# A change to a kernel

A Trainium2 kernel in raw Bass. Each change is traced through the code before it is run; then its result is given, and at the end why.

## The inputs

The reference program's inputs, by name, type and shape:

~~~text
x: float32 [4, 256, 512]
ctx_4096: float32 [4, 1601, 512]
L0_xattn_Wq: float32 [512, 512]
L0_xattn_Wk: float32 [512, 128]
L0_xattn_Wv: float32 [512, 128]
L0_xattn_Wo: float32 [512, 512]
L0_ffn_gate_w: float32 [16, 512]
L0_ffn_u: float32 [896, 512]
L0_ffn_g: float32 [896, 512]
L0_ffn_d: float32 [512, 896]
~~~

## The kernel

This version passes the check below. Parts that the changes do not touch are left out, as marked.

~~~python
from contextlib import ExitStack
import concourse.bass as bass
from concourse import mybir
F32 = mybir.dt.float32
F32R = mybir.dt.float32r
U32 = mybir.dt.uint32
ACT = mybir.ActivationFunctionType
ALU = mybir.AluOpType
AX = mybir.AxisListType
P = 128
B, S, D = 4, 256, 512
SK = 1601
C = D // P
HEADS, KV, HD = 32, 8, 16
REP = HEADS // KV
QC = REP * S
TILES = (SK + P - 1) // P
LAST = SK - (TILES - 1) * P
GROUPS = B * KV
NQ = QC // P
PIECES = 4
PIECE = 402
STARTS = [min(i * (PIECE - 2), SK - PIECE) for i in range(PIECES)]
UNITS = NQ * PIECES
PAIRS = UNITS // 2
FOUR = 4
E, INTER = 16, 56
F = E * INTER
# ... lines 29 to 32 left out
KROWS = 3 * HD
SROWS = KROWS + 2
HALF = QC // 2
ROWS = 64
KB = 1024
# ... lines 38 to 43 left out
AT_EARLY_END = AT_WORK + 23 * KB
AT_RES = AT_WORK + 17 * KB
AT_XN = AT_RES + 16 * KB
AT_WT = AT_XN + 32 * KB
# ... lines 48 to 57 left out
def k_base(nc):
    return (nc.sbuf_base + 63) // 64 * 64
def product(pe, out, lhsT, rhs, chunks, first=True, last=True, between=None):
    steps = [(p, q, c) for p, q in PARTS for c in chunks]
    for i, (p, q, c) in enumerate(steps):
        mm = pe.matmul(out, lhsT(p, c), rhs(q, c), start=first and i == 0,
# ... lines 64 to 67 left out
def project(nc, k):
    base = [k_base(nc) + AT_EARLY_END]
    def sb(name, shape, dt):
# ... lines 71 to 73 left out
        t = nc.alloc_sbuf_tensor_at(name, shape, dt, offset=base[0])
        base[0] += (size + 63) // 64 * 64
        return t
    def sem(name):
        return k.sem(name)
    wraw = sb("wraw", [P, C, D + 2 * P], F32)
    w = [sb(f"w{n}", [P, C, D + 2 * P], F32R) for n in ("hi", "lo")]
    tok = [sb(f"tok{i}", [P, 4, D], F32) for i in range(2)]
    tokT = [[k.at(f"tokT{n}{i}", [P, C, 4 * P], AT_TURNED + 8 * KB * (2 * i + j), F32R)
             for j, n in enumerate(("hi", "lo"))] for i in range(2)]
    out = [[sb(f"out{n}{i}", [P, 4 * P], F32R) for n in ("hi", "lo")] for i in range(2)]
    vT = k.at("vT", [P, 4 * P], AT_WO - 2 * KB)
# ... lines 86 to 89 left out
    assert base[0] - k_base(nc) <= AT_EXPAND
    band = [k.at(f"band{i}", [2 * E, F], AT_TURNED + 32 * KB + 4 * KB * i) for i in range(2)]
# ... lines 92 to 112 left out
    stored = [sem(f"stored{i}") for i in range(2)]
# ... lines 114 to 119 left out
    QU = 8
    X_TILES = B * S // P
# ... lines 122 to 134 left out
    def product_no(b, r):
        return 0 if is_first(b, r) else QU + 4 * b + r
    def x_tile(u, j):
        return 4 * (u + 1) + j
    def q_no(u, m):
        return 1 + 4 * u + m
    def sync(sp):
        def load_x(u):
            if u == 1:
                sp.wait_ge(turned, 4)
            sp.dma_start(tok[1 - u][:], x_tok[512 * u:512 * u + 512, :].rearrange("(t p) d -> p t d", p=P)
                         ).then_inc(tok_loaded[1 - u], 16)
        def load(b, r):
            if isinstance(b, int) and b == 0 and r < 2:
                if r == 1:
                    sp.wait_ge(turned, x_tile(1, 0))
            elif r < 2:
                sp.wait_ge(turned, first_tile(b - 1, r + 2) + tiles(r + 2))
            else:
                sp.wait_ge(turned, X_TILES + TILES * b + 4 * (r - 1))
            src = k.ctx[bass.ds(b, 1), 512 * r:512 * r + P * (tiles(r) - 1) + rows(r), :]
            sp.dma_start(tok[r % 2][0:rows(r), 0:tiles(r), :],
                         src.rearrange("o (t p) d -> p (o t) d", p=rows(r))).then_inc(tok_loaded[r % 2], 16)
# ... lines 158 to 174 stand in the diff
        load_weights(0, k.wv, D + P, D + 2 * P)
        load_weights(1, k.wk, D, D + P)
        load_x(0)
        load_weights(2, k.wq, 0, D)
        load_x(1)
        store_k(0, 0)
        load(0, 1)
        store_q(0)
        load(0, 2)
        store_q(1)
        load(0, 3)
        def batch(b):
            for r in range(4):
                load(b, r)
                if r < 3:
                    store_k(b - 1, r + 1)
            store_k(b, 0)
# ... lines 192 to 198 stand in the diff
        for raw, w_dram in ((k.g_raw, k.g), (k.u_raw, k.u)):
            sp.dma_start(raw[:], w_dram.rearrange("(m p) d -> p m d", p=P)).then_inc(k.gu_loaded, 16)
        for r in range(1, 4):
            store_k(B - 1, r)
    def gpsimd(pool):
        nc.gpsimd.memset(k.ident[:], 0.0).then_inc(id_zero, 1)
        pool.wait_ge(id_zero, 1)
        nc.gpsimd.affine_select(out=k.ident[:], in_=k.ident[:], compare_op=ALU.not_equal, fill=1.0, base=0,
                                pattern=[[-1, P]], channel_multiplier=1).then_inc(id_ready, 1)
        for i, (lo, hi) in enumerate(((D + P, D + 2 * P), (D, D + P), (0, D))):
            pool.wait_ge(w_loaded[i], 16)
            nc.gpsimd.tensor_copy(w[0][:, :, lo:hi], wraw[:, :, lo:hi]).then_inc(w_hi_done, 1)
            pool.wait_ge(w_hi_done, i + 1)
            nc.gpsimd.tensor_tensor(w[1][:, :, lo:hi], wraw[:, :, lo:hi], w[0][:, :, lo:hi].bitcast(F32),
                                    ALU.subtract).then_inc(w_ready, 1)
        pool.wait_ge(w_ready, 3)
        for i in range(2):
            k.fix_rows(pool, i)
        nc.gpsimd.memset(k.expand[:].bitcast(F32), 0.0).then_inc(consts, 1)
        nc.gpsimd.iota(k.expert_no[:], [[1, E]], base=0, channel_multiplier=0,
                       allow_small_or_imprecise_dtypes=True).then_inc(consts, 1)
# ... lines 220 to 222 left out
        for i in range(2):
            nc.gpsimd.affine_select(out=band[i][:], in_=band[i][:], compare_op=ALU.is_ge, fill=0.0,
                                    base=INTER * E * i, pattern=[[1, F]], channel_multiplier=-INTER
                                    ).then_inc(consts, 1)
            pool.wait_ge(consts, 5 + 2 * i)
            nc.gpsimd.affine_select(out=band[i][:], in_=band[i][:], compare_op=ALU.is_ge, fill=0.0,
                                    base=INTER - 1 - INTER * E * i, pattern=[[-1, F]], channel_multiplier=INTER
# ... lines 230 to 232 left out
    def tensor(pe):
        early = iter(range(UNITS))
        def row():
# ... lines 236 to 274 left out
        def unit(b, r, then, between=None):
# ... lines 276 to 280 left out
            product(pe, vt_bank[:, 0:cols], lambda p, c: w[p][:, c, D + P:D + 2 * P],
# ... lines 282 to 288 left out
            product(pe, kq_bank[r % 2][:, 0:cols], lambda p, c: w[p][:, c, D:D + P],
# ... lines 290 to 305 left out
        with pe.Fori(1, B - 1) as b:
            for r in range(4):
                unit(b, r, following(b, r))
        for r in range(4):
            unit(B - 1, r, following(B - 1, r) if r < 3 else None, row)
        for _ in range(UNITS):
            row()
    def scalar(act):
        act.sem_inc(v_free, 1)
        def turn_part(slot, j, t, np_, bank):
            act.wait_ge(turned, t + 1)
            src = turn_bank[bank].rearrange("p (c n) -> p c n", c=C)[:, :, 0:np_]
            nc.scalar.activation(tokT[slot][0][:, :, P * j:P * j + np_], src, ACT.Copy).then_inc(turn_hi, 1)
        def turn_x(u, some):
            if u == 1:
                act.wait_ge(kq_ready, 1)
            for j in some:
                turn_part(1 - u, j, x_tile(u, j), P, x_tile(u, j) % 3)
        def turn_ctx(b, r, some):
            if isinstance(b, int) and (b, r) == (0, 1):
                act.wait_ge(kq_ready, q_no(1, 0))
            elif some[0] == 0 and not is_first(b, r):
                act.wait_ge(kq_ready, QU + 4 * b + r - 1)
            for j in some[:tiles(r)]:
                turn_part(r % 2, j, first_tile(b, r) + j, rows(r), bank_no(r, j))
        def q_of(u, turn_next):
            for m in range(C):
# ... lines 333 to 339 stand in the diff
        def unit(b, r, then):
            if then:
                turn_ctx(*then, FIRST_TILES)
            n, np_ = tiles(r), rows(r)
            cols = P * (n - 1) + np_
            act.wait_ge(vt_ready, 4 * b + r + 1)
            nc.scalar.activation(vT[:, 0:cols], vt_bank[:, 0:cols], ACT.Copy).then_inc(vt_copied, 1)
            if is_first(b, r):
                turn_x(0, FIRST_TILES)
            if then and then[1] < 3:
# ... lines 350 to 356 stand in the diff
            act.wait_ge(v_ready, 4 * b + r + 1)
            dst = k.v[0:np_, bass.ds(2 * b, 2), 4 * r:4 * r + n, :].rearrange("p h t d -> p t h d")
            src = v_bank[0:np_, 0:P * n].rearrange("p (t h d) -> p t h d", t=n, h=2)
            nc.scalar.activation(dst, src, ACT.Copy).then_inc(v_free, 1)
        def std_of(u):
            act.wait_ge(var_ready, 4 * (u + 1))
            nc.scalar.activation(std[:, 4 * u:4 * u + 4], mean_var[:, 4 * u:4 * u + 4, 1], ACT.Sqrt,
                                 bias=k.eps[:]).then_inc(std_ready, 1)
        act.wait_ge(eps_ready, 1)
        turn_ctx(0, 0, range(4))
        std_of(0)
        unit(0, 0, None)
        std_of(1)
        q_of(0, lambda some: turn_x(1, some))
        q_of(1, lambda some: turn_ctx(0, 1, some))
        for r in range(1, 4):
            unit(0, r, following(0, r))
        with act.Fori(1, B - 1) as b:
            for r in range(4):
                unit(b, r, following(b, r))
        for r in range(4):
            unit(B - 1, r, following(B - 1, r) if r < 3 else None)
    def vector(dve):
        dve.sem_inc(k.rows_free, 3)
        def turn_part(slot, j, t, np_, bank):
            dve.wait_ge(turn_hi, t + 1)
            src = turn_bank[bank].rearrange("p (c n) -> p c n", c=C)[:, :, 0:np_]
            hi, lo = (tokT[slot][p][:, :, P * j:P * j + np_] for p in range(2))
            nc.vector.tensor_tensor(lo, src, hi.bitcast(F32), ALU.subtract).then_inc(turn_lo, 1)
        early = iter(range(UNITS))
        def row():
# ... lines 388 to 426 left out
                                        rstd[:, 4 * u + j:4 * u + j + 1], ALU.subtract, ALU.mult
                                        ).then_inc(ln_done, 1)
        def turn_x(u, some):
            for j in some:
                turn_part(1 - u, j, x_tile(u, j), P, x_tile(u, j) % 3)
        turn_ctx(0, 0, range(4))
        normalise(0)
        turn_x(0, FIRST_TILES)
        unit(0, 0, None)
        turn_x(0, LAST_TILE)
        normalise(1)
        q_of(0, lambda some: turn_x(1, some))
        q_of(1, lambda some: turn_ctx(0, 1, some))
        for r in range(1, 4):
            unit(0, r, following(0, r))
        with dve.Fori(1, B - 1) as b:
            for r in range(4):
                unit(b, r, following(b, r))
        for r in range(4):
            unit(B - 1, r, following(B - 1, r) if r < 3 else None, row)
# ... lines 447 to 453 stand in the diff
    def sb(name, shape, dt):
        size = 4
        for n in shape[1:]:
            size *= n
        t = nc.alloc_sbuf_tensor_at(name, shape, dt, offset=base[0])
        base[0] += (size + 63) // 64 * 64
        return t
    def sem(name):
        return k.sem(name)
    ks, qs = [None] * FOUR, [None] * FOUR
    def operands(i):
        ks[i] = sb(f"ks{i}", [P, SK], F32R)
        qs[i] = sb(f"qs{i}", [P, HALF], F32R)
    operands(0)
    piece_max = [sb(f"piece_max{i}", [P, UNITS], F32) for i in range(2)]
    neg_max = [sb(f"neg_max{i}", [P, NQ], F32) for i in range(2)]
    max_hi = [sb(f"max_hi{i}", [NQ, P], F32R) for i in range(2)]
    max_lo = [sb(f"max_lo{i}", [NQ, P], F32R) for i in range(2)]
    operands(1)
    assert base[0] - k_base(nc) <= AT_EARLY_END
    operands(2)
    assert base[0] - k_base(nc) <= AT_XN
    base[0] = k_base(nc) + AT_XN
    operands(3)
    base[0] = k_base(nc) + AT_PROBS
    vg = [sb(f"vg{i}", [P, TILES, 2 * HD], F32) for i in range(2)]
# ... lines 480 to 485 stand in the diff
    tick = sb("tick", [P, 1], F32)
    assert base[0] - k_base(nc) <= AT_GATE
    d_raw = k.at("d_raw", [P, C, F], AT_WO_PARTS)
    gate_raw = k.at("gate_raw", [E, D], AT_GATE_RAW)
    early_bank = [k.bank[:, i, :] for i in (3, 0, 1, 2)]
    score_bank = [k.bank[:, i, :] for i in range(3)]
    pv_bank = k.bank[:, 3, 0:S]
    row_bank = [k.bank[:, 4 + 2 * i:6 + 2 * i, :] for i in range(2)]
    fixed_rows = sem("fixed_rows")
    loaded = [sem(f"qk_loaded{i}") for i in range(FOUR)]
    max_loaded = [sem(f"max_loaded{i}") for i in range(FOUR)]
    rows_ready = sem("rows_ready")
    rows_free = sem("rows_free")
    max_ready = sem("max_ready")
    max_split = sem("max_split")
    scores_ready = sem("scores_ready")
    probs_ready = sem("probs_ready")
    v_ready = sem("vg_ready")
    pv_done = sem("pv_done")
# ... lines 505 to 510 stand in the diff
    att_ready = sem("att_ready")
    att_hi, att_lo = sem("att_hi"), sem("att_lo")
    d_loaded, gate_loaded, wo_loaded = sem("d_loaded"), sem("gate_loaded"), sem("wo_loaded")
    turned = sem("w_turned")
    copied = [sem(f"w_copied{i}") for i in range(2)]
    gate_lo = sem("gate_lo")
# ... lines 517 to 524 stand in the diff
    ONE_BANK = 8 + 8 + 6
    def keys(t):
        return P if t < TILES - 1 else LAST
    def units(part):
        return range(PAIRS * part // TILES, PAIRS * (part + 1) // TILES)
    def row_steps(g, i, t, last):
        ahead, part = divmod(t + AHEAD - TILES, TILES)
        g, i = g + 1 + ahead, i + 1 + ahead
        steps = []
        for u in units(part):
            if u == 3 and not (last and i > FOUR):
                steps.append((g - 1, i - 1, "max"))
            if not (last and i >= FOUR):
                steps.append((g, i, u))
        return steps
    def index(g, step, last=False):
        if step == "max":
            return UNITS + (PAIRS + 1) * g + (3 if not last else 0)
        return UNITS + (PAIRS + 1) * (g - 1) + step + (step >= 3)
    def early_bank_of(step):
        return early_bank[0 if step < ONE_BANK else 1 + (step - ONE_BANK) % 3]
    def first_rows(do):
        for part in range(AHEAD - TILES):
            for u in units(part):
# ... lines 549 to 575 left out
    def stage1_done(engine):
        engine.wait_ge(k.v_done, k.all_v)
        engine.wait_ge(k.v_free, k.all_v + 1)
        engine.wait_ge(k.kq_lo, k.all_kq)
        for i in range(2):
            engine.wait_ge(k.stored[i], k.all_stored)
    def fix_rows(pool, i):
        for low in (32, 96):
            nc.gpsimd.memset(ks[i][low:low + 32, :].bitcast(F32), 1.0).then_inc(fixed_rows, 1)
        pool.wait_ge(fixed_rows, 2 * (i + 1))
    def gpsimd(pool):
        stage1_done(pool)
        pool.wait_ge(k.consts, CONSTS)
        for i in range(2, FOUR):
            fix_rows(pool, i)
        for i in range(2):
            nc.gpsimd.memset(vg[i][:, :, HD:], 1.0).then_inc(fixed_rows, 1)
        for p in range(2):
            nc.gpsimd.memset(k.gateT[p][:, :, E:].bitcast(F32), 0.0).then_inc(fixed_rows, 1)
        def copy(h, i):
            for rows, t0, t1 in ((P, 0, TILES - 1), (LAST, TILES - 1, TILES)):
                src = k.v[0:rows, bass.ds(h + i // FOUR, 1), t0:t1, HD * (i % FOUR):HD * (i % FOUR + 1)]
                nc.gpsimd.tensor_copy(vg[i % 2][0:rows, t0:t1, 0:HD],
                                      src.rearrange("p o t d -> p (o t) d")).then_inc(v_ready, 1)
        def after():
            nc.gpsimd.tensor_tensor(tick[:], k.eps[:], k.eps[:], ALU.add)
# ... lines 602 to 607 stand in the diff
            pool.wait_ge(att_ready, h + 2)
            nc.gpsimd.tensor_copy(here[0], att[:]).then_inc(att_hi, 1)
            pool.wait_ge(att_hi, h + 1)
            after()
            nc.gpsimd.tensor_tensor(here[1], att[:], here[0].bitcast(F32), ALU.subtract).then_inc(att_lo, 1)
        pool.sem_inc(att_ready, 1)
        pool.sem_inc(att_lo, 1)
        copy(0, 0)
        copy(0, 1)
        pool.wait_ge(wo_loaded, 16)
        for i in range(2):
            pool.wait_ge(copied[i], (3 * FC + 1 - i) // 2)
        nc.gpsimd.tensor_copy(k.wo_part[0][:], k.wo_raw[:]).then_inc(wo_hi, 1)
        pool.wait_ge(wo_hi, 1)
        nc.gpsimd.tensor_tensor(k.wo_part[1][:], k.wo_raw[:], k.wo_part[0][:].bitcast(F32), ALU.subtract
                                ).then_inc(wo_lo, 1)
        def copy_next(h, i):
            pool.wait_ge(pv_done, TILES * (FOUR * h + i + 1))
            copy(h, i + 2)
        for i in range(FOUR):
            copy_next(0, i)
        with pool.Fori(1, TURNS - 1) as h:
            for i in range(FOUR):
                copy_next(h, i)
                if i == 2:
                    divide(h - 1)
        for i in range(FOUR - 2):
            copy_next(TURNS - 1, i)
        divide(TURNS - 2)
        divide(TURNS - 1)
    def load(sp, h, i):
# ... lines 639 to 684 stand in the diff
                sp.dma_start(inv[:, c, :], src).then_inc(inv_loaded, 16)
        stage1_done(sp)
        sp.dma_start(d_raw[:], k.d.rearrange("(c p) f -> p c f", p=P)).then_inc(d_loaded, 16)
        sp.dma_start(gate_raw[:], k.gate_w).then_inc(gate_loaded, 16)
        load(sp, 0, 2)
        load(sp, 0, 3)
        sp.dma_start(k.wo_raw[:], k.wo.rearrange("(c p) n -> p c n", p=P)).then_inc(wo_loaded, 16)
        put_max(0, 0)
        def group(h, i, first):
# ... lines 694 to 699 stand in the diff
        for i in range(FOUR):
            group(0, i, True)
        load_sums(0)
        with sp.Fori(1, TURNS - 1) as h:
            for i in range(FOUR):
                group(h, i, False)
            load_sums(h)
# ... lines 707 to 712 stand in the diff
                sp.wait_ge(scores_ready, 2 * TILES * (GROUPS - 1) + 1)
# ... lines 714 to 719 stand in the diff
        if step < ONE_BANK:
            pe.wait_ge(rows_free, step + 3)
        else:
            pe.wait_ge(rows_free, step + 1)
        if step == 0:
            pe.wait_ge(loaded[0], LOADS)
        j, piece, half = piece_of(step)
        rows = slice(ROWS * half, ROWS * half + KROWS)
        pe.matmul(early_bank_of(step)[:, 0:PIECE], qs[0][rows, P * j:P * (j + 1)],
                  ks[0][rows, STARTS[piece]:STARTS[piece] + PIECE], start=True, stop=True).then_inc(rows_ready, 1)
    def rows_step_pe(pe, g, i, step, last=False):
        bank = row_bank[index(i, step, last) % 2]
        if step == "max":
            pe.wait_ge(max_ready, g + 1)
        pe.wait_ge(rows_free, index(g, step, last) + 2)
        if step == "max":
            pe.transpose(bank[0:NQ, 0, 0:P], neg_max[i % 2][:], k.ident[:]).then_inc(rows_ready, 1)
            return
        if step == 0:
            pe.wait_ge(loaded[i % FOUR], LOADS * (g // FOUR + 1) if isinstance(g, int)
                       else LOADS // FOUR * (g - i % FOUR) + LOADS)
        for half in range(2):
            j, piece, half = piece_of(2 * step + half)
            rows = slice(ROWS * half, ROWS * half + KROWS)
            mm = pe.matmul(bank[:, half, 0:PIECE], qs[i % FOUR][rows, P * j:P * (j + 1)],
                           ks[i % FOUR][rows, STARTS[piece]:STARTS[piece] + PIECE], start=True, stop=True)
        mm.then_inc(rows_ready, 1)
    def tensor(pe):
        def rows_step(g, i, step, last=False):
# ... lines 749 to 755 stand in the diff
                    pe.wait_ge(probs_ready, HALVES * h + n - 1)
                elif n >= 3:
                    pe.wait_ge(probs_ready, HALVES * h + n - 2)
                pe.matmul(score_bank[n % HALVES % 3][0:keys(t), :],
                          ks[i % FOUR][ROWS * half:ROWS * half + SROWS, P * t:P * t + keys(t)],
                          qs[i % FOUR][ROWS * half:ROWS * half + SROWS, :], start=True, stop=True
                          ).then_inc(scores_ready, 1)
        def p_v(h, i, t):
            g, s = FOUR * h + i, TILES * i + t
            pe.wait_ge(probs_ready, 2 * (TILES * g + t + 1))
            if t == 0:
                pe.wait_ge(v_ready, 2 * (g + 1))
                pe.wait_ge(pv_free, g + 1)
            for j in range(REP):
                mm = pe.matmul(pv_bank[32 * j:32 * (j + 1), :], vg[i % 2][0:keys(t), t, :],
                               probs[s % FOUR][0:keys(t), S * j:S * (j + 1)],
                               start=t == 0, stop=t == TILES - 1)
            mm.then_inc(pv_done, 1)
        def slot(h, i, t, last):
            scores(h, i, t)
            steps = row_steps(FOUR * h + i, i, t, last)
# ... lines 777 to 779 left out
        def turn_weights(n):
            for at, loaded_sem, count in ((0, k.gu_loaded, 32), (2 * FC, d_loaded, 16), (3 * FC, gate_loaded, 16)):
                if n == at:
# ... lines 783 to 795 left out
        pe.wait_ge(k.kq_lo, k.all_kq)
        pe.wait_ge(k.v_free, k.all_v + 1)
# ... lines 798 to 808 left out
        with pe.Fori(0, TURNS - 1) as h:
            for i, t in turn_slots(False):
                slot(h, i, t, False)
        for i, t in turn_slots(True):
            slot(TURNS - 1, i, t, True)
        p_v(TURNS - 1, FOUR - 1, TILES - 1)
    def scalar(act):
        act.sem_inc(pv_free, 1)
        for i in range(2):
            act.sem_inc(pv_moved[i], MOVES)
# ... lines 819 to 823 left out
        def exponential(h, i, t):
            s = TILES * i + t
            for half in range(2):
                n = 2 * s + half
                act.wait_ge(scores_ready, HALVES * h + n + 1)
                nc.scalar.activation(probs[s % FOUR][0:keys(t), HALF * half:HALF * (half + 1)],
                                     score_bank[n % HALVES % 3][0:keys(t), :], ACT.Exp, scale=HD ** -0.5
                                     ).then_inc(probs_ready, 1)
        def take_pv(h, i):
            g = FOUR * h + i
            act.wait_ge(pv_done, TILES * (g + 1))
            act.wait_ge(pv_moved[i % 2], MOVES * (2 * h + i // 2 + 1))
            nc.scalar.activation(pv[i % 2][:], pv_bank, ACT.Copy).then_inc(pv_free, 1)
        exponential(0, 0, 0)
        with act.Fori(0, TURNS - 1) as h:
# ... lines 839 to 842 left out
        for i, t in turn_slots(True):
            exponential(TURNS - 1, i, t)
            if t == 0:
                take_pv(TURNS - 1, i - 1)
        take_pv(TURNS - 1, FOUR - 1)
    def invert(dve, turns):
        dve.wait_ge(sums_loaded, 16 * turns + 16)
        nc.vector.reciprocal(inv_sums[:], sums[:]).then_inc(inv_ready, 1)
# ... lines 851 to 854 left out
    def early_step_dve(dve, step):
        dve.wait_ge(rows_ready, step + 1)
        j, piece, half = piece_of(step)
        at = (NQ // 2 * half + j) * PIECES + piece
        nc.vector.tensor_reduce(piece_max[0][:, at:at + 1], early_bank_of(step)[:, 0:PIECE], AX.X, ALU.max
# ... lines 860 to 862 left out
    def rows_step_dve(dve, g, i, step, last=False):
        bank, n = row_bank[index(i, step, last) % 2], index(g, step, last)
        dve.wait_ge(rows_ready, n + 1)
        if step == "max":
            nc.vector.tensor_copy(max_hi[i % 2][:], bank[0:NQ, 0, 0:P]).then_inc(max_split, 1)
            dve.wait_ge(max_split, g + 1)
            nc.vector.tensor_tensor(max_lo[i % 2][:], bank[0:NQ, 0, 0:P], max_hi[i % 2][:].bitcast(F32),
# ... lines 870 to 876 left out
    def vector(dve):
# ... lines 878 to 880 left out
        def copy_weights(n):
            src = turned_bank(n).rearrange("p (c n) -> p c n", c=C)
            if n % 2:
                dve.wait_ge(turned, n + 1)
                nc.vector.tensor_copy(turned_home(n), src).then_inc(copied[1], 1)
        def row_and_weights(g, i, step):
            n = next(weights, None)
            if n is not None:
                copy_weights(n)
            rows_step(g, i, step)
        dve.wait_ge(k.v_done, k.all_v)
        dve.wait_ge(k.consts, CONSTS)
        first_rows(row_and_weights)
        for n in weights:
            copy_weights(n)
        n = W_UNITS - 1
        assert n % 2
        dve.wait_ge(copied[1], W_UNITS // 2)
        nc.vector.tensor_tensor(k.gateT[1][:, :, 0:E], turned_bank(n).rearrange("p (c n) -> p c n", c=C),
                                k.gateT[0][:, :, 0:E].bitcast(F32), ALU.subtract).then_inc(gate_lo, 1)
        stage1_done(dve)
        nc.vector.memset(sums[:], 1.0).then_inc(sums_loaded, 16)
        for g, ii, step in row_steps(0, 0, 0, False):
            rows_step(g, ii, step)
        with dve.Fori(0, TURNS - 1) as h:
# ... lines 906 to 923 stand in the diff
    k.att_lo, k.wo_lo, k.w_lo, k.pv_free, k.pv_moved = att_lo, wo_lo, w_lo, pv_free, pv_moved
    k.row_pieces = rows_free, index(GROUPS - 1, PAIRS - 1) + 1 + 3
    k.all_moved = MOVES * (2 * TURNS + 1)
    k.load, k.fix_rows, k.rows_free = load, fix_rows, rows_free
    k.early_step_pe, k.early_step_dve = early_step_pe, early_step_dve
    k.invert_last = lambda dve: invert(dve, TURNS)
    return Programs(sync, gpsimd, tensor, scalar, vector)
def mix(nc, k):
    def sem(name):
        return k.sem(name)
    T = S // P
    NT = B * T
    room = {"small": AT_WO, "more": AT_GATE_RAW}
    def tiny(name, shape, dt=F32, where="small"):
        size = 4
        for n in shape[1:]:
            size *= n
        t = k.at(name, shape, room[where], dt)
        room[where] += (size + 63) // 64 * 64
        return t
    xn = [tiny(f"xn{t}", [P, D]) for t in range(2)]
# ... lines 945 to 951 left out
    w1, w2, w = (tiny(f"w_{n}", [P, NT, E], where="more") for n in ("first", "second", "both"))
    wparts = tiny("wparts", [P, NT, 2 * E], where="more")
    assert room["small"] <= AT_TURNED and room["more"] <= AT_EXPAND
    ltT = k.at("ltT", [E, B * S], AT_ATT)
    wo_bank = [k.bank[:, i, :] for i in range(T)]
    turn_bank = [k.bank[:, 2 + i, :] for i in range(2)]
    lt_bank = [k.bank[:, 4 + i, 0:S] for i in range(2)]
# ... lines 959 to 977 left out
    def gpsimd(pool):
        pool.wait_ge(k.att_lo, GROUPS // FOUR + 1)
        nc.gpsimd.memset(k.wT[:].bitcast(F32), 0.0).then_inc(wt_zero, 1)
    def tensor(pe):
        def project_out(t):
# ... lines 983 to 987 left out
            product(pe, wo_bank[t % 2], lambda p, c: k.att[p][:, C * b + c, col:col + P],
                    lambda p, c: k.wo_part[p][:, c, :], range(C)).then_inc(wo_ready, 1)
        def turn(t):
            pe.wait_ge(xn_ready, t + 1)
            if t == 1:
                pe.wait_ge(k.pv_free, GROUPS + 1)
# ... lines 994 to 999 left out
        def logits_of(b):
# ... lines 1001 to 1005 left out
            product(pe, lt_bank[b % 2], lambda p, c: k.gateT[p][:, c, :],
                    lambda p, c: k.xnT[p][:, c, S * b:S * (b + 1)], range(C)).then_inc(lt_ready, 1)
# ... lines 1008 to 1016 left out
        logits_of(B - 1)
        for b in range(B):
# ... lines 1019 to 1029 left out
    def scalar(act):
# ... lines 1031 to 1034 left out
        for t in range(NT):
# ... lines 1036 to 1042 left out
            if b >= 0 and t % T == T - 1:
                act.wait_ge(lt_ready, b + 1)
                nc.scalar.activation(ltT[:, S * b:S * (b + 1)], lt_bank[b % 2][0:E, :], ACT.Copy
                                     ).then_inc(lt_copied, 1)
        b = B - 1
        act.wait_ge(lt_ready, b + 1)
        nc.scalar.activation(ltT[:, S * b:S * (b + 1)], lt_bank[b % 2][0:E, :], ACT.Copy).then_inc(lt_copied, 1)
# ... lines 1050 to 1056 left out
    def vector(dve):
# ... lines 1058 to 1077 left out
        def split(t):
            if t == 0:
                for i in range(2):
                    dve.wait_ge(k.pv_moved[i], k.all_moved)
            dve.wait_ge(turn_hi, t + 1)
            hi, lo = (k.xnT[p][:, :, P * t:P * (t + 1)] for p in range(2))
            V.tensor_tensor(lo, turn_bank[t % 2].rearrange("p (c n) -> p c n", c=C), hi.bitcast(F32),
# ... lines 1085 to 1101 left out
        def over(column):
            return column.broadcast_to([P, NT, E])
# ... lines 1104 to 1113 left out
        mark(V.tensor_tensor(prob[:], exps[:], over(inv_total[:].unsqueeze(2)), ALU.mult))
# ... lines 1115 to 1125 left out
        mark(V.tensor_tensor(share[:], top[:, :, 0:2], inv_two[:].unsqueeze(2).broadcast_to([P, NT, 2]), ALU.mult))
        numbers = k.expert_no[:].unsqueeze(1).broadcast_to([P, NT, E])
        for dst, n in ((w1, 0), (w2, 1)):
            mark(V.tensor_tensor(dst[:], numbers, over(at_f[:, :, n:n + 1]), ALU.is_equal))
        marked()
        for dst, n in ((w1, 0), (w2, 1)):
            mark(V.tensor_tensor(dst[:], dst[:], over(share[:, :, n:n + 1]), ALU.mult))
# ... lines 1133 to 1140 left out
def experts(nc, k):
    def sem(name):
        return k.sem(name)
    T = S // P
    h = [k.at(f"h_{n}", [P, FC, S], AT_ATT + 7 * KB * i, F32R) for i, n in enumerate(("hi", "lo"))]
    work = AT_ATT + 14 * KB
    BANK = (0, 1, 0, 1, 0, 1, 2)
    tanh = [k.at(f"tanh{i}", [P, S], work + KB * i) for i in range(3)]
    gated = k.at("gated", [P, S], work + 3 * KB)
    gated_up = k.at("gated_up", [P, S], work + 4 * KB)
    full = [k.at(f"h_full{i}", [P, S], work + KB * (5 + i)) for i in range(3)]
    gu_bank = [k.bank[:, i, :] for i in range(3)]
    share_bank = [k.bank[:, 3 + i, 0:S] for i in range(3)]
# ... lines 1154 to 1164 left out
    stored = sem("y_stored")
    def turn_slots():
        return [divmod(s, FC) for s in range(2, FC + 2)]
    def sync(sp):
        y = k.y.rearrange("b (t p) d -> p b t d", p=P)
        with sp.Fori(0, B) as b:
            sp.wait_ge(y_ready, T * (b + 1))
            sp.dma_start(y[:, bass.ds(b, 1)].rearrange("p o t d -> p (o t) d"),
                         k.res[:, bass.ds(T * b, T), :]).then_inc(stored, 16)
        sp.wait_ge(stored, 16 * B)
    def gate_up(pe, b, m):
        for i, w in enumerate((k.gT, k.uT)):
            product(pe, gu_bank[BANK[m]][:, S * i:S * (i + 1)], lambda p, c: w[p][:, c, P * m:P * (m + 1)],
                    lambda p, c: k.xnT[p][:, c, bass.ds(S * b, S)], range(C))
    def tensor(pe):
        def first(b, m):
# ... lines 1181 to 1184 left out
            pe.matmul(share_bank[BANK[m]], k.expand[:, P * m:P * (m + 1)], k.wT[:, bass.ds(S * b, S)],
                      start=True, stop=True).then_inc(gu_ready, 1)
        def second(b, m):
# ... lines 1188 to 1190 left out
            for t in range(T):
                mm = product(pe, down_bank[t], lambda p, c: h[p][:, c, P * t:P * (t + 1)],
                             lambda p, c: k.dT[p][:, c, :], [m], first=m == 0, last=m == FC - 1)
# ... lines 1194 to 1197 left out
        first(0, 0)
        first(0, 1)
        with pe.Fori(0, B - 1) as b:
            for i, m in turn_slots():
                first(b + i, m)
                second(b, FC * i + m - 2)
        for i, m in turn_slots():
            if i == 0:
                first(B - 1, m)
            second(B - 1, FC * i + m - 2)
    def scalar(act):
        def gate(b, m):
            act.wait_ge(gu_ready, FC * b + m + 1)
            nc.scalar.activation(tanh[BANK[m]][:], gu_bank[BANK[m]][:, 0:S], ACT.Tanh, scale=0.5
# ... lines 1212 to 1218 left out
        with act.Fori(0, B - 1) as b:
# ... lines 1220 to 1222 left out
        for m in range(2, FC):
            gate(B - 1, m)
            hi_part(B - 1, m - 1)
        hi_part(B - 1, FC - 1)
    def vector(dve):
        dve.sem_inc(down_free, 1)
        V = nc.vector
        def gate(b, m):
            n, i = FC * b + m, BANK[m]
            dve.wait_ge(tanh_ready, n + 1)
            V.scalar_tensor_tensor(gated[:], tanh[i][:], 1.0, gu_bank[i][:, 0:S], ALU.add, ALU.mult
                                   ).then_inc(gated_ready, 1)
            dve.wait_ge(gated_ready, n + 1)
            V.tensor_tensor(gated_up[:], gu_bank[i][:, S:2 * S], gated[:], ALU.mult).then_inc(up_ready, 1)
# ... lines 1237 to 1242 left out
        def output(b):
            dve.wait_ge(down_ready, b + 1)
            for t in range(T):
                res = k.res[:, bass.ds(T * b + t, 1), :].rearrange("p o d -> p (o d)")
# ... lines 1247 to 1252 left out
        with dve.Fori(0, B - 1) as b:
# ... lines 1254 to 1257 left out
        for m in range(2, FC):
            gate(B - 1, m)
            lo_part(B - 1, m - 1)
        lo_part(B - 1, FC - 1)
        output(B - 1)
    k.gate_up = gate_up
    return Programs(sync, None, tensor, scalar, vector)
def build(nc, x, ctx_4096, wq, wk, wv, wo, gate_w, u, g, d, y):
    with ExitStack() as ctx:
# ... lines 1267 to 1270 left out
        fixed = k_base(nc)
        def at(name, shape, offset, dt=F32):
            return nc.alloc_sbuf_tensor_at(name, shape, dt, offset=fixed + offset)
        k.at = at
        k.ident = at("ident", [P, P], AT_IDENT)
        k.eps = at("eps", [P, 1], AT_EPS)
        k.expert_no = at("expert_no", [P, E], AT_NUMBERS)
        k.g_raw, k.u_raw = (at(f"{n}_raw", [P, FC, D], AT_ATT + 14 * KB * i) for i, n in enumerate(("g", "u")))
        k.att = [at(f"att_{n}", [P, B * C, S], AT_ATT + 16 * KB * i, F32R) for i, n in enumerate(("hi", "lo"))]
        k.wo_raw = at("wo_raw", [P, C, D], AT_WO)
        k.wo_part = [at(f"wo_{n}", [P, C, D], AT_WO_PARTS + 8 * KB * i, F32R) for i, n in enumerate(("hi", "lo"))]
        shapes = [P, C, F], [P, C, F], [P, FC, D]
        k.gT_full, k.uT_full, k.dT_full = (at(f"{n}T_full", shape, AT_TURNED + 14 * KB * i)
                                           for i, (n, shape) in enumerate(zip("gud", shapes)))
        k.gT, k.uT, k.dT = ([at(f"{n}T_{p}", shape, start + 14 * KB * i, F32R)
                             for p, start in (("hi", AT_V), ("lo", AT_TURNED))]
                            for i, (n, shape) in enumerate(zip("gud", shapes)))
        k.gateT = [at(f"gateT_{n}", [P, C, P], AT_GATE + 2 * KB * i, F32R) for i, n in enumerate(("hi", "lo"))]
        k.expand = at("expand", [P, F], AT_EXPAND, F32R)
        k.res = at("res", [P, B * S // P, D], AT_RES)
# ... lines 1291 to 1300 stand in the diff
        stages = project(nc, k), attend(nc, k), mix(nc, k), experts(nc, k)
        block = ctx.enter_context(nc.Block())
        @block.sync
        def _(sp):
            for stage in stages:
                if stage.sync:
                    stage.sync(sp)
        @block.gpsimd
        def _(pool):
            for stage in stages:
                if stage.gpsimd:
                    stage.gpsimd(pool)
        @block.tensor
        def _(pe):
            for stage in stages:
                stage.tensor(pe)
        @block.scalar
        def _(act):
            for stage in stages:
                stage.scalar(act)
# ... lines 1321 to 1326 left out
_OUTS = [((B, S, D), 'float32')]
def kernel(**inputs):
# ... lines 1329 to 1334 left out
    for name in _INS:
        a = _np.ascontiguousarray(inputs[name])
        arrays[f"in_{name}_dram"] = a
        args.append(nc.dram_tensor(f"in_{name}_dram", a.shape, _mybir.dt.from_np(a.dtype), kind="ExternalInput").ap())
    for i, (shape, dtype) in enumerate(_OUTS):
        dt = _mybir.dt.from_np(_np.dtype(dtype))
        args.append(nc.dram_tensor(f"out_{i}_dram", shape, dt, kind="ExternalOutput").ap())
# ... lines 1342 to 1345 left out
~~~

## The check

Each version is built for the chip and then run in the instruction-level simulator with its race detector on. The run must end, and the outputs must be finite and agree with the reference within bounds. A version can fail by a data race, a semaphore race, a deadlock, NaN or inf, wrong values, a read of memory that it has not written, or a refusal by the build. The simulator fills memory that was never written with NaN and refuses most reads of bytes that still belong to an earlier tile.

## Change 1, to the kernel above

~~~diff
--- before.py
+++ after.py
@@ -158,17 +158,20 @@
         def store_k(b, r):
             sp.wait_ge(kq_lo, product_no(b, r) + 1)
             n = P * (tiles(r) - 1) + rows(r)
-            for part in range(2):
-                sp.dma_start(k.k_dram[part, bass.ds(P * b, P), 512 * r:512 * r + n],
-                             out[r % 2][part][:, 0:n].bitcast(F32)).then_inc(stored[r % 2], 16)
+            rows_ = k.k_dram[bass.ds(P * b, P), :, 512 * r:512 * r + n]
+            hi, lo = (part[:, 0:n].bitcast(F32) for part in out[r % 2])
+            sp.dma_start(rows_[:, 0:2, :], hi.unsqueeze(1).broadcast_to([P, 2, n])).then_inc(stored[r % 2], 16)
+            sp.dma_start(rows_[:, 2, :], lo).then_inc(stored[r % 2], 16)
         def store_q(u):
             for m in range(C):
                 n = q_no(u, m)
                 sp.wait_ge(kq_lo, n + 1)
-                for part in range(2):
-                    dst = k.q_dram[part, 2 * D * u:2 * D * (u + 1), :].rearrange("(b n) q -> n b q", b=2)
-                    sp.dma_start(dst[P * m:P * (m + 1)], out[n % 2][part][:].bitcast(F32)
-                                 .rearrange("p (b q) -> p b q", b=2)).then_inc(stored[n % 2], 16)
+                dst = k.q_dram[2 * D * u:2 * D * (u + 1), :, :].rearrange("(b n) c q -> n b c q", b=2)
+                dst = dst[P * m:P * (m + 1)]
+                hi, lo = (part[:].bitcast(F32).rearrange("p (b q) -> p b q", b=2) for part in out[n % 2])
+                for c in (0, 2):
+                    sp.dma_start(dst[:, :, c, :], hi).then_inc(stored[n % 2], 16)
+                sp.dma_start(dst[:, :, 1, :], lo).then_inc(stored[n % 2], 16)
         def load_weights(i, w_dram, lo, hi):
             sp.dma_start(wraw[:, :, lo:hi], w_dram.rearrange("(c p) n -> p c n", p=P)).then_inc(w_loaded[i], 16)
         load(0, 0)
@@ -192,7 +195,7 @@
         with sp.Fori(1, B - 1) as b:
             batch(b)
         for i in range(2):
-            sp.wait_ge(stored[i], 32 * (QU // 2 + 2))
+            sp.wait_ge(stored[i], 48 * QU // 2 + 32 * 2)
         for i in range(2):
             k.load(sp, 0, i)
         batch(B - 1)
@@ -333,7 +336,7 @@
                 n = q_no(u, m)
                 act.wait_ge(kq_ready, n + 1)
                 if n >= 2:
-                    act.wait_ge(stored[n % 2], 32 * (n // 2))
+                    act.wait_ge(stored[n % 2], 48 * (n // 2) - (0 if n % 2 else 16))
                 nc.scalar.activation(out[n % 2][0][:], kq_bank[n % 2], ACT.Copy).then_inc(kq_hi, 1)
                 if m > 0 and m < C - 1:
                     turn_next((FIRST_TILES, LAST_TILE)[m - 1])
@@ -350,7 +353,7 @@
                 turn_ctx(*then, LAST_TILE)
             act.wait_ge(kq_ready, product_no(b, r) + 1)
             if not is_first(b, r):
-                act.wait_ge(stored[r % 2], 32 * (QU // 2 + 2 * b + r // 2))
+                act.wait_ge(stored[r % 2], 48 * QU // 2 + 32 * (2 * b + r // 2))
             nc.scalar.activation(out[r % 2][0][:, 0:cols], kq_bank[r % 2][:, 0:cols], ACT.Copy).then_inc(kq_hi, 1)
             if is_first(b, r):
                 turn_x(0, LAST_TILE)
@@ -447,7 +450,7 @@
         for _ in range(UNITS):
             row()
     k.consts, k.stored, k.v_free, k.kq_lo, k.v_done = consts, stored, v_free, kq_lo, v_ready
-    k.all_stored, k.all_v, k.all_kq = 32 * (QU // 2 + 2 * B), 4 * B, QU + 4 * B
+    k.all_stored, k.all_v, k.all_kq = 48 * QU // 2 + 32 * 2 * B, 4 * B, QU + 4 * B
     return Programs(sync, gpsimd, tensor, scalar, vector)
 def attend(nc, k):
     base = [k_base(nc) + AT_WORK]
@@ -480,6 +483,7 @@
     probs = [sb(f"probs{i}", [P, QC], F32) for i in range(FOUR)]
     pv = [sb(f"pv{i}", [P, S], F32) for i in range(2)]
     sums = sb("sums", [P, FOUR * QC // P], F32)
+    assert base[0] - k_base(nc) <= AT_WT
     inv_sums = sb("inv_sums", [P, FOUR * QC // P], F32)
     inv = sb("inv", [P, 2, S], F32)
     att = sb("att", [P, 2, S], F32)
@@ -505,6 +509,7 @@
     pv_free = sem("pv_free")
     pv_moved = [sem(f"pv_moved{i}") for i in range(2)]
     sums_loaded = sem("sums_loaded")
+    att_loaded = sem("att_loaded")
     inv_ready = sem("inv_ready")
     inv_stored = sem("inv_stored")
     inv_loaded = sem("inv_loaded")
@@ -517,8 +522,8 @@
     wo_hi, wo_lo = sem("wo_hi"), sem("wo_lo")
     w_hi, w_lo = sem("w_hi"), sem("w_lo")
     TURNS = GROUPS // FOUR
-    LOADS = 16 * 10
-    MOVES = 16 * (REP + 1)
+    LOADS = 16 * 4
+    MOVES = 16
     HALVES = 2 * FOUR * TILES
     FIXED = 2 * FOUR + 4
     AHEAD = TILES + 6
@@ -602,6 +607,7 @@
         def divide(h):
             here = [x[:, bass.ds(2 * h, 2), :] for x in k.att]
             pool.wait_ge(att_lo, h + 1)
+            pool.wait_ge(att_loaded, 32 * (h + 1))
             pool.wait_ge(inv_loaded, 32 * (h + 1))
             after()
             nc.gpsimd.tensor_tensor(att[:], here[1].bitcast(F32), inv[:], ALU.mult).then_inc(att_ready, 1)
@@ -639,46 +645,37 @@
         g = FOUR * h + i
         if isinstance(h, int) and h == 0:
             sp.wait_ge(fixed_rows, 2 * (i + 1))
+        k_rows = k.k_dram[bass.ds(HD * g, HD), :, :].rearrange("d c s -> (d c) s")
+        q_rows = REP * HD * g
         for half in range(2):
-            at = ROWS * half
-            for row, part, n in ((0, 0, 2), (2 * HD, 1, 1)):
-                sp.dma_start(ks[i][at + row:at + row + n * HD, :].bitcast(F32),
-                             k.k_dram[part, bass.ds(HD * g, HD), :].partition_broadcast(n)
-                             ).then_inc(loaded[i], 16)
-            for row, part in ((0, 0), (HD, 1), (2 * HD, 0)):
-                src = k.q_dram[part, bass.ds(REP * HD * g + HALF // S * HD * half, HALF // S * HD), :]
-                sp.dma_start(qs[i][at + row:at + row + HD, :].bitcast(F32).rearrange("d (h q) -> d h q", q=S),
-                             src.rearrange("(h d) q -> d h q", d=HD)).then_inc(loaded[i], 16)
+            at = slice(ROWS * half, ROWS * half + KROWS)
+            sp.dma_start(ks[i][at, :].bitcast(F32), k_rows).then_inc(loaded[i], 16)
+            src = k.q_dram[bass.ds(q_rows + HALF // S * HD * half, HALF // S * HD), :, :]
+            sp.dma_start(qs[i][at, :].bitcast(F32).rearrange("r (h q) -> r h q", q=S),
+                         src.rearrange("(h d) c q -> (d c) h q", d=HD)).then_inc(loaded[i], 16)
     def sync(sp):
         def put_max(g, i, last=False):
             sp.wait_ge(rows_free, index(g, "max", last) + 1 + 3)
             for n, src in enumerate((max_hi, max_lo)):
-                for half in range(2):
-                    row = ROWS * half + KROWS + n
-                    sp.dma_start(qs[i % FOUR][row:row + 1, :].bitcast(F32).rearrange("o (j q) -> o j q", q=P),
-                                 src[i % 2][NQ // 2 * half:NQ // 2 * (half + 1), :].bitcast(F32)
-                                 ).then_inc(max_loaded[i % FOUR], 16)
+                sp.dma_start(qs[i % FOUR][KROWS + n::ROWS, :].bitcast(F32).rearrange("a (j q) -> a j q", q=P),
+                             src[i % 2][:].bitcast(F32)).then_inc(max_loaded[i % FOUR], 16)
         def put_pv(h, i):
             sp.wait_ge(pv_free, FOUR * h + i + 2)
-            for j in range(REP):
-                row = 64 * (i % 2) + HD * j
-                sp.dma_start(k.att[1][row:row + HD, bass.ds(2 * h + i // 2, 1), :].bitcast(F32)
-                             .rearrange("p o q -> p (o q)"), pv[i % 2][32 * j:32 * j + HD, :]
-                             ).then_inc(pv_moved[i % 2], 16)
-            if i == 0:
-                sp.wait_ge(sums_loaded, 16 * (h + 1))
-            sp.dma_start(k.sums_dram[REP * i:REP * (i + 1), :], pv[i % 2][HD::32, :]).then_inc(pv_moved[i % 2], 16)
+            sp.dma_start(k.pv_dram[bass.ds(P * (FOUR * h + i), P), :], pv[i % 2][:]).then_inc(pv_moved[i % 2], 16)
         def load_sums(h):
             for i in range(2):
                 sp.wait_ge(pv_moved[i], MOVES * (2 * h + 3))
-            sp.wait_ge(inv_ready, h + 1)
-            sp.dma_start(sums[:], k.sums_dram.rearrange("(a n) (b q) -> (a n b) q", a=2, b=8)
-                         ).then_inc(sums_loaded, 16)
-        def replicate(h):
+            heads = k.pv_dram[bass.ds(P * FOUR * h, P * FOUR), :].rearrange("(n r) q -> n r q", r=2 * HD)
+            sp.dma_start(sums[:], heads[:, HD, :].rearrange("n (b q) -> n b q", b=8)).then_inc(sums_loaded, 16)
+            for c in range(2):
+                sp.dma_start(k.att[1][:, bass.ds(2 * h + c, 1), :].rearrange("p o q -> p (o q)").bitcast(F32),
+                             heads[8 * c:8 * (c + 1), 0:HD, :]).then_inc(att_loaded, 16)
+        def store_inv(h):
             sp.wait_ge(inv_ready, h + 2)
             sp.wait_ge(att_ready, h + 1)
             sp.dma_start(k.inv_dram.rearrange("(a n) (b q) -> (a n b) q", a=2, b=8), inv_sums[:]
                          ).then_inc(inv_stored, 16)
+        def replicate(h):
             sp.wait_ge(inv_stored, 16 * (h + 1))
             for c in range(2):
                 src = k.inv_dram[8 * c:8 * (c + 1), :].unsqueeze(1).broadcast_to([8, HD, S])
@@ -694,6 +691,8 @@
             put_max(FOUR * h + i + 1, i + 1)
             sp.wait_ge(scores_ready, 2 * TILES * (FOUR * h + i + 1))
             load(sp, h + 1, i)
+            if i == 0 and not first:
+                store_inv(h - 1)
             if i == 1 and not first:
                 replicate(h - 1)
             put_pv(h, i)
@@ -707,6 +706,8 @@
         for i in range(FOUR):
             if i < FOUR - 1:
                 put_max(GROUPS - FOUR + i + 1, i + 1, last=i == FOUR - 2)
+            if i == 0:
+                store_inv(TURNS - 2)
             if i == 1:
                 replicate(TURNS - 2)
             if i == FOUR - 1:
@@ -714,6 +715,7 @@
                 sp.dma_start(k.res[:], k.x.rearrange("b (t p) d -> p (b t) d", p=P)).then_inc(k.x_loaded, 16)
             put_pv(TURNS - 1, i)
         load_sums(TURNS - 1)
+        store_inv(TURNS - 1)
         replicate(TURNS - 1)
         sp.wait_ge(inv_loaded, 32 * TURNS)
     def early_step_pe(pe, step):
@@ -749,7 +751,7 @@
             rows_step_pe(pe, g, i, step, last)
         def scores(h, i, t):
             if t == 0:
-                pe.wait_ge(max_loaded[i % FOUR], 64 * (h + i // FOUR + 1))
+                pe.wait_ge(max_loaded[i % FOUR], 32 * (h + i // FOUR + 1))
             for half in range(2):
                 n = 2 * (TILES * i + t) + half
                 if n >= HALVES:
@@ -906,18 +908,18 @@
             for i, t in turn_slots(False):
                 for g, ii, step in row_steps(FOUR * h + i, i, t, False):
                     rows_step(g, ii, step)
-                if (i, t) == (0, 8):
+                if (i, t) == (0, 10):
                     invert(dve, h)
         for i, t in turn_slots(True):
             for g, ii, step in row_steps(FOUR * (TURNS - 1) + i, i, t, True):
                 rows_step(g, ii, step, ii == FOUR - 1)
-            if (i, t) == (0, 8):
+            if (i, t) == (0, 10):
                 invert(dve, TURNS - 1)
         dve.wait_ge(scores_ready, 2 * TILES * (GROUPS - 2))
         dve.wait_ge(v_ready, 2 * GROUPS)
         for i, (w, parts) in enumerate(((k.gT_full, k.gT), (k.uT_full, k.uT), (k.dT_full, k.dT))):
             if i == 2:
-                dve.wait_ge(max_loaded[FOUR - 1], 64 * TURNS)
+                dve.wait_ge(max_loaded[FOUR - 1], 32 * TURNS)
             nc.vector.tensor_copy(parts[0][:], w[:]).then_inc(w_hi, 1)
             dve.wait_ge(w_hi, i + 1)
             nc.vector.tensor_tensor(parts[1][:], w[:], parts[0][:].bitcast(F32), ALU.subtract).then_inc(w_lo, 1)
@@ -1291,10 +1293,10 @@
         k.xnT = [at(f"xnT_{n}", [P, C, B * S], AT_XN + 16 * KB * i, F32R) for i, n in enumerate(("hi", "lo"))]
         k.wT = at("wT", [P, B * S], AT_WT, F32R)
         k.v = at("v", [P, 2 * B, TILES, REP * HD], AT_V)
-        k.k_dram = nc.dram_tensor("k_parts", [2, GROUPS * HD, SK], F32, kind="Internal").ap()
-        k.q_dram = nc.dram_tensor("q_parts", [2, B * D, S], F32, kind="Internal").ap()
-        k.sums_dram, k.inv_dram = (nc.dram_tensor(n, [FOUR * REP, S], F32, kind="Internal").ap()
-                                   for n in ("sums", "inv_sums_dram"))
+        k.k_dram = nc.dram_tensor("k_parts", [GROUPS * HD, 3, SK], F32, kind="Internal").ap()
+        k.q_dram = nc.dram_tensor("q_parts", [B * D, 3, S], F32, kind="Internal").ap()
+        k.pv_dram = nc.dram_tensor("raw_pv", [GROUPS * P, S], F32, kind="Internal").ap()
+        k.inv_dram = nc.dram_tensor("inv_sums_dram", [FOUR * REP, S], F32, kind="Internal").ap()
         k.sem = lambda name: ctx.enter_context(nc.semaphore(name))
         k.gu_loaded = ctx.enter_context(nc.semaphore("gu_loaded"))
         k.x_loaded = ctx.enter_context(nc.semaphore("x_loaded"))
~~~

### Trace

1. Hunks in order.
 - `store_k`, `store_q`: `k_dram` and `q_dram` now interleave three parts per row. There are 2 DMAs per K store and 3 per Q store on `stored[0..1]`.
 - The `stored` waits of sync and scalar, and `all_stored`, change.
 - An assert is added after `sums`. Semaphore `att_loaded` is new. `LOADS` is 64 and `MOVES` is 16.
 - `divide` waits on `att_loaded`. `load` uses 4 DMAs. `put_max` uses 2 DMAs with partition step 64.
 - `put_pv` stores all of `pv` to `pv_dram`. `load_sums` fills `sums` and `att[1]` from it. `store_inv` is split from `replicate`, and the two calls sit in different groups.
 - The `max_loaded` waits use 32. `invert` moves to slot (0, 10). DRAM tensors are redeclared.

2. Do the parts still pair? K row 3d+c holds hi, hi, lo for c=0,1,2. Q holds hi at 0 and 2, lo at 1. The products are hi·hi, hi·lo and lo·hi, as before. In the Q load, (d c) has a single stride S with 48 rows, and h steps 48·S. The destination is `[48, 2, 256]`. Group 9 reads K rows 144..159, which are batch 1's 128 + 16, and Q rows 576.., which are 512 + 64. This closes.

3. `stored` by hand. Slot 0 takes K(0,0) = 32, then n=2,4,6,8 at 48 each. The wait at n=2 is 48-16 = 32, at n=4 it is 80 = 32+48, and at n=8 it is 176 = 32+144. Slot 1 at n=3 waits 48. K(0,1) waits 192 = 4·48. K(0,2) waits 192+32 = 224 = 32+192. K(1,0) waits 256 = 192+64. Sync waits 256 before `k.load`, which is batch 0's K and Q in each slot. At the end there is 192 + 8·32 = 448 = `all_stored`. Each slot's next store follows a scalar wait that covers the previous ones, so these increments cannot mix.

4. `loaded`: 2 halves × 2 DMAs = 64 = `LOADS`. The register form is 16·(g-i)+64, which is 64h+64 for g=4h+i. Reuse follows `scores_ready`, which PE raises after its own `loaded` wait. The memset ones in rows 48, 49, 112 and 113 of `ks` are untouched, because each load covers 48 rows from 0 or 64, after `fixed_rows`.

5. `put_max`: `48+n::64` gives partitions 48+n and 112+n, with destination `[2,4,128]` from `[8,128]`. Order (a j) matches rows 0..7, so each half receives its own four rows. The earlier `pv[...][HD::32, :]` used a stepped partition dim, and dim 0 alone names partitions, as the SBUF page of the Trainium skill asks. Differing dims of equal size also occur in `replicate`. The count is 2·16 = 32, matching the waits.

6. Is all of `pv` written before its full store? Four matmuls write `pv_bank[32*j:32*(j+1), :]` using 32 columns of `vg`. Columns 0..15 come from `copy` and 16..31 from the memset, so all 128 rows are defined. In DRAM, head n=4i+j has its sum in row 16. `sums` receives (n b) q = 128×32, the old order. `att[1]` row 16·(n mod 8)+d equals 64·(i%2)+16j+d, and the column is 2h+i//2. The values agree.

7. `pv_moved`: the initial 16 plus one DMA per group. `take_pv(0,0)` needs 16, `take_pv(0,2)` needs 32 after `put_pv(0,0)`. `load_sums(h)` waits 16·(2h+3) on both, which is the initial 16 plus 2(h+1) stores. Each same-slot store follows the scalar wait through `pv_free`. Closed for all eight turns, 272 = `all_moved`.

8. `load_sums` lost its `inv_ready` wait. Can it overwrite `sums` while `invert` reads it? For h≥1, `store_inv(h-1)` in group (h,0) waits `inv_ready` ≥ h+1, which needs `invert(dve, h)`. For h=0, later `put_max` calls wait for `rows_free` from vector steps issued after slot (0,10) of turn 0, and the PSUM page of the Trainium skill calls VectorE's queue strict FIFO. The memset precedes that too. `invert(h+1)` overwrites `inv_sums` only after `load_sums(h)`, itself after `replicate(h-1)` waited on `inv_stored`. `inv_dram` and `inv` are protected by `att_ready`.

9. Could the new position deadlock? TILES=13 and AHEAD=19, so at t=10 the part is 3 and the unit is 3, which performs the "max" of group 4h+1 before `invert`. Sync's `put_max(4h+1)` can therefore pass. `invert(h)` needs `load_sums(h-1)`, already issued. `store_inv(h-1)` then needs `inv_ready` h+1. At the tail, `store_inv(7)` needs 9 inverts, numbers 0 to 8, with `invert_last` as number 8. It also needs `att_ready` 8, given by `divide(6)`. No cycle appears.

10. The added assert limits `sums` to `AT_WT`. `AT_PROBS` is in left-out lines, so the total cannot be formed. The diff does not move `sums`.

11. Now the new semaphore. `load_sums(h)` issues two DMAs, each `.then_inc(att_loaded, 16)`. The pool waits `pool.wait_ge(att_loaded, 32 * (h + 1))`. The totals are right: 32 for h=0, 64 for h=1. Question: can DMAs of `load_sums(h+1)` raise it before `divide(h)` has waited, with those of h still incomplete?

12. Take h=0. `divide(0)` runs in pool turn 1 after `copy_next(1, 2)`. `load_sums(1)` is issued after `put_pv(1,3)`, whose `pv_moved` needs `pv_free`, `take_pv(1,3)`, and PE's p_v of group 7. PE waits there for `v_ready` ≥ 16. Group 7 is copied by `copy_next(1, 1)`, since that call copies group 4+1+2. This comes before `divide(0)` on the pool queue. So the chain does not include the pool's `att_loaded` wait.

13. Do other sync waits before `load_sums(1)` close it? `store_inv(0)` waits `att_ready` ≥ 1, met by the pool's initial increment. Its `inv_ready` ≥ 2 needs `invert(1)`, which waits `sums_loaded` 32. That covers the `sums` DMA, not the two `att[1]` DMAs behind it. `replicate(0)` waits `inv_stored` 16, again another DMA. `put_max` and `load` depend on vector and PE. None waits for `att_loaded` 32. `inv_loaded` differs: its next increments follow `att_ready` ≥ 2, raised by `divide(0)` itself.

14. So no wait for turn 0's `att_loaded` count stands before turn 1's increments. Counted alone, one turn-0 DMA (16) plus one turn-1 DMA (16) also meets the wait for 32. The DMA page of the Trainium skill warns of this: DMAs of one issuer do not complete in FIFO order, and two in flight sharing a semaphore let a wait pass early. The same gap recurs at the middle turn, h=3: `divide(3)` waits 128, and `load_sums(4)` needs only group 19's copy from `copy_next(4,1)`. At the end, `load_sums(7)` waits for group 31, copied by `copy_next(7,1)`, while `divide(6)` comes after it.

15. Weighing. Counts, layouts and wait cycles close. The remaining fault is `att_loaded`: increments of `load_sums(h+1)` have no order with the pool's wait for turn h. In simulated time the DMAs of turn h would normally land a whole turn earlier, so values would likely be right. A detector working on order rather than time should report a wait that different increments can meet. A data race on `att[1]` could be reported as well, but the semaphore is the primary cause. The forecast is a semaphore race, with some doubt about how strictly it is detected.

Verdict before the run: it fails with a semaphore race (chance of passing: 30 in 100).

### Result

The version failed with a semaphore race.

~~~text
SemaphoreRace: SP (I-647) increments semaphore 151:att_loaded from 32 to 48 and is not ordered after Pool (I-878)'s wait for it >= 32, which can be met by SP (I-425) (incremented it to 16), SP (I-426) (incremented it to 32) and also by SP (I-426) (incremented it to 32) and this update: on hardware the wait may pass after either.
~~~

## Trying a fix

Step 14 found this: SP's I-425 and I-426 are the two `att[1]` DMAs of `load_sums(0)`, I-647 belongs to `load_sums(1)`, and Pool's I-878 is `divide(0)`'s wait for 32. `store_inv(h)` precedes `load_sums(h+1)` everywhere, so waiting there for turn h's 32 counts supplies the missing order.

~~~diff
--- before.py
+++ after.py
@@ -674,4 +674,5 @@
             sp.wait_ge(inv_ready, h + 2)
             sp.wait_ge(att_ready, h + 1)
+            sp.wait_ge(att_loaded, 32 * (h + 1))
             sp.dma_start(k.inv_dram.rearrange("(a n) (b q) -> (a n b) q", a=2, b=8), inv_sums[:]
                          ).then_inc(inv_stored, 16)
~~~

Each `att_loaded` increment of turn h+1 now follows SP's wait for all 32 * (h + 1) counts, so it comes after the increments that `divide(h)` counts. The new wait needs only DMAs already issued, so it adds no cycle, and the totals stand. The risk is a fault hidden so far: `load_sums` lost its `inv_ready` wait, and the tail reuses the memory of `sums` in left-out lines. A pass is likelier than not. Chance of passing: 77 in 100.

The patched version passed the check.

The pass confirms that the added wait clears the report; the patched version was not run on a chip. It cures the fault and keeps the whole change. SP now holds the `inv_dram` store until both `att[1]` DMAs land, which that store does not need. A wait for `32 * h` at the top of `load_sums(h)` should also serve. The forecast's "the tail reuses the memory of `sums` in left-out lines" was a guess at lines not shown.

## Why change 1 failed

The DMA page of the Trainium skill gives the rule: with two DMAs in flight on one semaphore, a wait can pass early on the other's engine completions. Before the change, SP waited on `pv_moved` for the `att[1]` DMAs before it sent `sums`, and `inv_loaded` carried that order to the Pool. No run shows harm from this on a chip (not run).

The trace in hindsight. Steps 11 to 14 decided it: they follow the `att_loaded` increments to the missing order. The patched version does not place the later increments after the Pool's wait; it places them after the increments that this wait counts, which is enough.

Step 1 is false for the end of the program: it says of `store_inv` and `replicate` that "the two calls sit in different groups", but for turn `TURNS - 1` they stand next to each other after `load_sums(TURNS - 1)`. Nothing rested on it. The counts that steps 12 and 14 use hold on recount: 32 and 128 for `divide(0)` and `divide(3)`, group 7, group 19 and group 31.

Step 10 rested on left-out lines; the patched version leaves that assert in place and builds. The result settles the doubt in step 15 about detection. A data race on `att[1]`, which step 15 held possible, was not reported.

To carry over. When a change adds a DMA semaphore that several turns share, check that each turn's first increment is ordered after the consumer's wait for the previous turn, or after the increments which that wait counts. A wait on another semaphore's initial increment gives neither order by itself; what it waits for must itself come after one of the two.
